# A change to a kernel

A Trainium2 kernel in raw Bass. Each change is traced through the code before it is run; then its result is given, and at the end why.

## The inputs

From the reference program:

~~~python
kernel_name = 'mk_xattn_ffn_d1_seqx_r8_f188b9'
~~~

The reference program's inputs, by name, type and shape:

~~~text
x: float32 [8, 128, 256]
ctx_2048: float32 [8, 128, 256]
L0_xattn_time_decay: float32 [256]
L0_xattn_time_first: float32 [256]
L0_ffn_norm_w: float32 [256]
L0_ffn_gate_w: float32 [32, 256]
L0_ffn_w13: float32 [32, 256, 256]
L0_ffn_w2: float32 [32, 128, 256]
L0_ffn_shared_gate_w: float32 [256, 128]
L0_ffn_shared_up_w: float32 [256, 128]
L0_ffn_shared_down_w: float32 [128, 256]
~~~

## The kernel

This version passes the check below. Parts that the changes do not touch are left out, as marked.

~~~python
import concourse.bass as bass
from concourse import mybir
from contextlib import ExitStack
F32 = mybir.dt.float32
BF16 = mybir.dt.bfloat16
I32 = mybir.dt.int32
U32 = mybir.dt.uint32
ALU = mybir.AluOpType
ACT = mybir.ActivationFunctionType
AX = mybir.AxisListType
P = 128
B, T, C = 8, 128, 256
E, K, F = 32, 4, 128
CAP = 2 * B * T * K // E
HC = C // P
ROWS_E = B * T
LN_EPS, RMS_EPS = 1e-5, 1e-6
EXP_LN = 6
PICKS = B * T * K
RW = C + 2 * K
OUTSIDE = 16384
U_MAX = 60.0
POOL_SUMS = (1, 3, 6)
FIRST = 2
W2L = 4
SHARED_AFTER = 5
WB = 4
def xattn_moe(nc, x, ctx_in, time_decay, time_first, norm_w, gate_w, w13, w2, sh_gate, sh_up, sh_down, out):
    ctx = ExitStack()
    with ctx:
        def sb(name, shape, dt=F32):
            return ctx.enter_context(nc.sbuf_tensor(name, shape, dt))
        def sem(name):
            return ctx.enter_context(nc.semaphore(name))
        rows_in = nc.dram_tensor("rows_in", (E * ROWS_E, RW), F32, kind="Internal").ap()
        rows_out = nc.dram_tensor("rows_out", (PICKS, C), F32, kind="Internal").ap()
        last_rows = nc.dram_tensor("last_rows", (E, C), F32, kind="Internal").ap()
        x_all = sb("x_all", [P, B, C])
        v_all = sb("v_all", [P, B, C])
# ... lines 40 to 55 left out
        iota_e = sb("iota_e", [P, E])
# ... lines 57 to 69 left out
        gwT = sb("gwT", [P, HC, E])
        sgu = sb("sgu", [P, HC, 2, F])
        sdn = sb("sdn", [P, C])
        zeros = sb("zeros", [P, 4 * RW])
        neg_half = sb("neg_half", [P, B])
        st1 = sb("st1", [P, B, 6])
        mv1 = sb("mv1", [P, B, 2])
# ... lines 77 to 81 left out
        S = sb("S", [P, 2, 2, HC, T])
        ND = sb("ND", [P, 2, 2, HC, T])
        ln_den = sb("ln_den", [P, 2, HC, T])
        R0 = sb("R0", [P, 2, HC, T])
        DR = sb("DR", [P, 2, HC, T])
        R = sb("R", [P, 2, HC, T])
        Y = sb("Y", [P, 2, HC, T])
# ... lines 89 to 109 left out
        picked = sb("picked", [P, 2, K, E])
        last_idx = sb("last_idx", [P, 2], I32)
        late_row = sb("late_row", [P, C])
        w13b = [sb(f"w13b{q}", [P, HC, 2, F]) for q in range(WB)]
        w2_all = sb("w2_all", [P, E, C])
        xg = [sb(f"xg{q}", [P, 2, RW]) for q in range(WB)]
        own = sb("own", [P, WB, 2, K])
        owned = sb("owned", [P, WB, 2])
        pick_idx = sb("pick_idx", [P, WB, 2], I32)
        xT = sb("xT", [P, 2, HC, CAP])
        sg = sb("sg", [P, 2, CAP])
        act_t = sb("act_t", [P, 2, CAP])
        sg_all = sb("sg_all", [P, B, T])
        yo = sb("yo", [P, WB, 2, C])
        G = sb("G", [P, B, K, C])
        res = sb("res", [P, B, C])
        part = sb("part", [P, 2, K - 1, C])
        pool_part = sb("pool_part", [P, K - 1, C])
        bank = [ctx.enter_context(nc.psum_tensor(f"bank{i}", [P, 512], F32)) for i in range(8)]
        XT = [bank[j][:, :].rearrange("p (a h t) -> p a h t", a=2, h=HC) for j in range(2)]
        YT = [bank[2 + j][:, 0:C] for j in range(2)]
        NT = [bank[4 + j][:, 0:C].rearrange("p (h t) -> p h t", h=HC) for j in range(2)]
        LG = bank[6][:, 0:E]
        PO = bank[6][:, 64:64 + E]
        TOT = bank[6][:, 128:128 + E]
        SGU = bank[7][:, 0:2 * T].rearrange("p (a t) -> p a t", a=2)
        GWT = bank[7][:, 320:320 + HC * E].rearrange("p (h e) -> p h e", h=HC)
        COLT = bank[7][:, 256:256 + 3 * HC]
        FX = [bank[j][:, :].rearrange("p (h s) -> p h s", h=HC) for j in range(2)]
        FG = [bank[2 + j][:, :].rearrange("p (a s) -> p a s", a=2) for j in range(2)]
        FY = [bank[4 + j][:, :].rearrange("p (a c) -> p a c", a=2) for j in range(2)]
# ... lines 141 to 146 left out
            gu_ready gu_done sh_s sh_a tot_ready big_done beyond_done sh_y sh_b f_xt f_x f_g f_s f_a f_y f_yo tail_part res_ready weighted pool_part_done pool_res_ready""".split()
        s = {n: sem(n) for n in names}
        scattered = [sem(f"scattered{b}") for b in range(B)]
        w_in = [sem(f"w_in{q}") for q in range(WB)]
        w2_in = [sem(f"w2_in{g}") for g in range(W2L)]
        xg_in = [sem(f"xg_in{q}") for q in range(WB)]
        row_out = [sem(f"row_out{q}") for q in range(WB)]
        gathered = [sem(f"gathered{b}") for b in range(B + 1)]
        last_stored = [sem(f"last_stored{q}") for q in range(WB)]
        zeroed = [sem(f"zeroed{a}") for a in range(2)]
        last_in = sem("last_in")
        late_out = sem("late_out")
        out_done = sem("out_done")
        pool_out_done = sem("pool_out_done")
        def run(stages):
            for n in range(min(lag for lag, _ in stages), B + max(lag for lag, _ in stages)):
                for lag, stage in stages:
                    if 0 <= n - lag < B:
                        stage(n - lag, (n - lag) % 2)
        block = ctx.enter_context(nc.Block())
        @block.sync
        def _(sp):
            xv = x.rearrange("b t c -> t b c")
            vv = ctx_in.rearrange("b t c -> t b c")
            for lo, hi, x_in, v_in in ((0, FIRST, "x0_in", "v0_in"), (FIRST, B, "x1_in", "v1_in")):
                sp.dma_start(x_all[:, lo:hi, :], xv[:, lo:hi, :]).then_inc(s[x_in], 16)
                if lo == 0:
                    sp.dma_start(gw[:, :], gate_w).then_inc(s["gw_in"], 16)
                sp.dma_start(v_all[:, lo:hi, :], vv[:, lo:hi, :]).then_inc(s[v_in], 16)
            sp.dma_start(sgu[:, :, 0, :], sh_gate.rearrange("(h p) f -> p h f", p=P)).then_inc(s["sh_in"], 16)
            sp.dma_start(sgu[:, :, 1, :], sh_up.rearrange("(h p) f -> p h f", p=P)).then_inc(s["sh_in"], 16)
            sp.wait_ge(s["zero_set"], 1)
            zv = rows_in.rearrange("(e n) c -> n e c", n=ROWS_E)
            for a in range(2):
                for e in range(0, E, 2):
                    sp.dma_start(zv[a * P:(a + 1) * P, e:e + 2, :],
                                 zeros[:, 0:2 * RW].rearrange("p (e c) -> p e c", e=2)).then_inc(zeroed[a], 16)
            sp.dma_start(sdn[:, :], sh_down).then_inc(s["sdn_in"], 16)
            def load_weights(e, q):
                sp.dma_start(w13b[q][:, :, :, :].rearrange("p h a f -> p h (a f)"),
                             w13[bass.ds(e, 1)].rearrange("o (h p) f -> p (o h) f", p=P)).then_inc(w_in[q], 16)
            def load_rows(e, q):
                sp.dma_start(xg[q][:, :, :],
                             rows_in[bass.ds(e * ROWS_E, CAP), :].rearrange("(a p) c -> p a c", p=P))\
                    .then_inc(xg_in[q], 16)
            def store_last(e, q):
                sp.wait_ge(s["f_yo"], e + 1)
                sp.dma_start(last_rows[bass.ds(e, 1), :], yo[P - 1:P, q, 1, :]).then_inc(last_stored[q], 16)
            for q in range(WB):
                load_weights(q, q)
            n = E // W2L
            for g in range(W2L):
                sp.dma_start(w2_all[:, g * n:(g + 1) * n, :], w2[g * n:(g + 1) * n].rearrange("e p c -> p e c"))\
                    .then_inc(w2_in[g], 16)
            for b in range(B):
                sp.wait_ge(scattered[b], 16 * K)
            for q in range(WB):
                load_rows(q, q)
            def refill(e, q, n, first=False):
                sp.wait_ge(s["f_xt"], e + 1)
                sp.wait_ge(s["own_done"], e + 1)
                load_rows(e + WB, q)
                if not first:
                    sp.wait_ge(s["f_g"], e)
                    load_weights(e - 1 + WB, (q - 1) % WB)
                    store_last(e - 1, (q - 1) % WB)
            for q in range(WB):
                refill(q, q, 0, q == 0)
            with sp.Fori(1, E // WB - 1) as i:
                for q in range(WB):
                    refill(WB * i + q, q, i)
            sp.wait_ge(s["f_g"], E - WB)
            load_weights(E - 1, WB - 1)
            for e in range(E - WB - 1, E):
                store_last(e, e % WB)
            ov = out.rearrange("b t c -> t b c")
            for q in range(WB):
                sp.wait_ge(row_out[q], 32 * E // WB)
            sp.wait_ge(s["fixed"], 1)
            picks = rows_out.rearrange("(b p k) c -> b p k c", b=B, k=K)
            for b in range(B):
                for n, ks in enumerate((slice(0, K),) if b < B - 1 else (slice(0, K // 2), slice(K // 2, K))):
                    sp.dma_start(G[:, b, ks], picks[b, :, ks, :]).then_inc(gathered[b + n], 16)
            mine = [b for b in range(B) if b not in POOL_SUMS]
            for n, b in enumerate(mine):
                sp.wait_ge(s["res_ready"], n + 1)
                sp.dma_start(ov[:, b:b + 1, :], res[:, b:b + 1, :]).then_inc(out_done, 16)
            sp.wait_ge(out_done, 16 * len(mine))
            for q in range(WB):
                sp.wait_ge(last_stored[q], 16 * E // WB)
        @block.gpsimd
        def _(pool):
            pool.memset(zeros[:, :], 0.0).then_inc(s["zero_set"], 1)
            pool.memset(ident[:, :], 0.0).then_inc(s["ident_set"], 1)
            pool.memset(tri[:, :], 1.0).then_inc(s["tri_set"], 1)
            pool.memset(ones[:, :], 1.0).then_inc(s["consts"], 1)
# ... lines 243 to 247 left out
            pool.iota(iota_e[:, :], [[1, E]], base=1, channel_multiplier=0,
                      allow_small_or_imprecise_dtypes=True).then_inc(s["consts"], 1)
            pool.iota(slot0[:, :], [[ROWS_E, E]], base=0, channel_multiplier=0,
                      allow_small_or_imprecise_dtypes=True).then_inc(s["consts"], 1)
            pool.iota(tags[:, :, K:2 * K], [[T * K, B], [1, K]], base=-OUTSIDE, channel_multiplier=K,
                      allow_small_or_imprecise_dtypes=True).then_inc(s["pickno_ready"], 1)
            pool.wait_ge(s["ident_set"], 1)
            pool.affine_select(out=ident[:, :], in_=ident[:, :], compare_op=ALU.not_equal, fill=1.0, base=0,
# ... lines 256 to 260 left out
            for n, (lo, hi) in enumerate(((0, FIRST), (FIRST, B))):
                pool.wait_ge(s["mv1_done"], hi)
                pool.tensor_scalar(ve1[:, lo:hi], mv1[:, lo:hi, 1], LN_EPS, 1.0, ALU.add, ALU.mult).then_inc(s["ve1_done"], 1)
                pool.wait_ge(s["ve1_done"], n + 1)
                pool.tensor_tensor(rstd1[:, lo:hi], ve1[:, lo:hi], neg_half[:, lo:hi], ALU.pow).then_inc(s["rstd1_done"], 1)
            def norm_scales(b, j):
                pool.wait_ge(s["ve2_done"], b + 1)
                pool.tensor_tensor(rs2[:, j, :], ve2[:, j, :], neg_half[:, 0:2], ALU.pow).then_inc(s["rs2_done"], 1)
            def scatter(b, j):
                pool.wait_ge(zeroed[0], 16 * E // 2)
                if b:
                    pool.wait_ge(zeroed[1], 16 * E // 2)
                pool.wait_ge(s["n_ready"], b + 1)
                pool.wait_ge(s["tagged"], b + 1)
# ... lines 275 to 280 left out
            pool.wait_ge(s["slot_max_done"], 1)
            pool.partition_all_reduce(slot_top[:, :], slot_max[:, :], P, bass.bass_isa.ReduceOp.max).then_inc(s["slot_top_done"], 1)
            def scatter_out(e, q):
                pool.wait_ge(s["pick_ready"], e + 1)
                pool.wait_ge(s["f_yo"], e + 1)
                pool.sem_inc(s["held_pool"], 1)
                for a in range(2):
                    pool.indirect_dma_start(rows_out, bass.IndirectOffsetOnAxis(ap=pick_idx[:, q, a:a + 1], axis=0),
                                            yo[:, q, a, :], None, bounds_check=PICKS - 1, oob_is_err=False)\
                        .then_inc(row_out[q], 16)
            pool.wait_ge(s["overflow_done"], 1)
            pool.wait_ge(s["last_all_done"], 2)
            flag = pool.value_load(overflow[0:1, 0:1], min_val=0, max_val=1)
            with pool.Fori(0, E // WB) as i:
                for q in range(WB):
                    scatter_out(WB * i + q, q)
            with pool.If(flag != 0):
                for q in range(WB):
                    pool.wait_ge(last_stored[q], 16 * E // WB)
                for m in range(B * K):
                    pool.tensor_copy(last_idx[:, 0:1], last_all[:, m:m + 1]).then_inc(s["last_set"], 1)
                    pool.tensor_copy(last_idx[:, 1:2], late_all[:, m:m + 1]).then_inc(s["last_set"], 1)
                    pool.wait_ge(s["last_set"], 2 * m + 2)
                    pool.indirect_dma_start(late_row[:, :], None, last_rows,
                                            bass.IndirectOffsetOnAxis(ap=last_idx[:, 0:1], axis=0),
                                            bounds_check=E - 1, oob_is_err=False).then_inc(last_in, 16)
                    pool.wait_ge(last_in, 16 * (m + 1))
                    pool.indirect_dma_start(rows_out, bass.IndirectOffsetOnAxis(ap=last_idx[:, 1:2], axis=0),
# ... lines 309 to 312 left out
            for n, b in enumerate(POOL_SUMS):
                for k in range(K):
# ... lines 315 to 319 left out
                    pool.tensor_tensor(dst, G[:, b, k, :], src, ALU.add)\
                        .then_inc(s["pool_res_ready" if k == K - 1 else "pool_part_done"], 1)
        @block.scalar
        def _(act):
# ... lines 324 to 341 left out
            def exp_k(b, j):
                act.wait_ge(s["nb1_done"], 1 if b < FIRST else 2)
                if b >= 2:
                    act.wait_ge(s["xt_ready"], b - 1)
                act.activation(ek[:, j, :], x_all[:, bass.ds(b, 1), :].rearrange("p o c -> p (o c)"), ACT.Exp,
                               bias=nb1[:, bass.ds(b, 1)], scale=rstd1[:, bass.ds(b, 1)]).then_inc(s["ek_ready"], 1)
# ... lines 348 to 369 left out
            def normed(b, j):
                act.wait_ge(s["nb2_done"], b + 1)
                act.activation(n_row[:, b, 0:C], x1[:, j, :], ACT.Identity, bias=nb2[:, j, 1:2],
                               scale=rs2[:, j, 1:2]).then_inc(s["n_ready"], 1)
            def base(b, j):
                act.wait_ge(s["one_rs2_done"], b + 1)
                act.activation(base_all[:, bass.ds(b, 1), :].rearrange("p o c -> p (o c)"), x1[:, j, :], ACT.Identity,
                               bias=nb2[:, j, 0:1], scale=one_rs2[:, j, :]).then_inc(s["base_ready"], 1)
            def normed_T(b, j):
                act.wait_ge(s["nt_ready"], b + 1)
                if b >= 2:
                    act.wait_ge(s["gu_ready"], b - 1)
                for h in range(HC):
                    act.activation(hT[:, j, h, :], NT[j][:, h, :], ACT.Copy, scale=nw[:, h:h + 1]).then_inc(s["hT_ready"], 1)
            def negative_max(b, j):
                act.wait_ge(s["top_ready"], b + 1)
                if b >= 2:
                    act.wait_ge(s["ew_ready"], b - 1)
                act.activation(nmax[:, j, :], top8[:, j, 0:1], ACT.Copy, scale=-1.0).then_inc(s["nmax_done"], 1)
            def pick_weights(b, j):
                act.wait_ge(s["nmax_done"], b + 1)
                act.activation(ew[:, b, :], top8[:, j, 0:K], ACT.Exp, bias=nmax[:, j, :],
                               accum_out=esum[:, b:b + 1]).then_inc(s["ew_ready"], 1)
            def tag_rows(b, j):
                act.wait_ge(s["expert_ready"], b + 1)
                act.activation(n_row[:, b, C:RW], tags[:, b, :], ACT.Copy).then_inc(s["tagged"], 1)
            def shared_to_sbuf(b, j):
                act.wait_ge(s["gu_ready"], b + 1)
                act.activation(gu_all[:, :, b, :], SGU, ACT.Copy).then_inc(s["gu_done"], 1)
# ... lines 399 to 401 left out
            act.activation(sg_all[:, :, :], gu_all[:, 0], ACT.Silu).then_inc(s["sh_s"], 1)
            def rows_to_sbuf(e, j):
                act.wait_ge(s["f_xt"], e + 1)
                act.wait_ge(s["f_g"], e - 1) if not isinstance(e, int) or e >= 2 else None
                for h in range(HC):
                    act.activation(xT[:, j, h, :], FX[j][:, h, :], ACT.Copy, scale=nw[:, h:h + 1]).then_inc(s["f_x"], 1)
            def silu(e, j):
                act.wait_ge(s["f_g"], e + 1)
                act.wait_ge(s["f_a"], e - 1) if not isinstance(e, int) or e >= 2 else None
                act.activation(sg[:, j, :], FG[j][:, 0, :], ACT.Silu).then_inc(s["f_s"], 1)
            rows_to_sbuf(0, 0)
            for e in range(WB):
                rows_to_sbuf(e + 1, (e + 1) % 2)
                silu(e, e % 2)
            with act.Fori(1, E // WB - 1) as i:
                for q in range(WB):
                    rows_to_sbuf(WB * i + q + 1, (q + 1) % 2)
                    silu(WB * i + q, q % 2)
            for e in range(E - WB, E):
                if e < E - 1:
                    rows_to_sbuf(e + 1, (e + 1) % 2)
                silu(e, e % 2)
# ... lines 424 to 431 left out
            for n, b in enumerate(POOL_SUMS):
                act.wait_ge(s["pool_res_ready"], n + 1)
                act.dma_start(ov[:, b:b + 1, :], res[:, b:b + 1, :]).then_inc(pool_out_done, 16)
            act.wait_ge(pool_out_done, 16 * len(POOL_SUMS))
        @block.vector
        def _(dve):
            def first_shift(n, lo, hi):
                dve.wait_ge(s["mv1_done"], hi)
                dve.wait_ge(s["rstd1_done"], n + 1)
                dve.scalar_tensor_tensor(out=nb1[:, lo:hi], in0=mv1[:, lo:hi, 0], scalar=-1.0, in1=rstd1[:, lo:hi],
                                         op0=ALU.mult, op1=ALU.mult).then_inc(s["nb1_done"], 1)
            def first_stats(lo, hi):
                for b in range(lo, hi):
                    dve.bn_stats(st1[:, b, :], x_all[:, b, :]).then_inc(s["st1_done"], 1)
                dve.wait_ge(s["st1_done"], hi)
                for b in range(lo, hi):
                    dve.bn_aggr(mv1[:, b, :], st1[:, b, :]).then_inc(s["mv1_done"], 1)
# ... lines 449 to 452 left out
            dve.wait_ge(s["tf_clamped"], 1)
            dve.tensor_scalar(low[:, :], tfc[:, :], 0.0, -1.0, ALU.max, ALU.mult).then_inc(s["low_done"], 1)
            first_shift(0, 0, FIRST)
            dve.wait_ge(s["cols_done"], 1)
# ... lines 457 to 463 left out
            def others_stats(b, j):
                if b == 0:
                    dve.wait_ge(s["x1_in"], 16)
                    first_stats(FIRST, B)
            def others_shift(b, j):
                if b == 0:
                    first_shift(1, FIRST, B)
            def times_v(b, j):
                if b in (0, FIRST):
                    dve.wait_ge(s["v1_in" if b else "v0_in"], 16)
                dve.wait_ge(s["ek_ready"], b + 1)
                dve.tensor_tensor(ekv[:, j, :], ek[:, j, :], v_all[:, b, :], ALU.mult).then_inc(s["ekv_ready"], 1)
# ... lines 476 to 500 left out
            def newton_step(b, j):
                dve.wait_ge(s["dr_done"], b + 1)
                if b >= 2:
                    dve.wait_ge(s["y_ready"], b - 1)
                dve.scalar_tensor_tensor(out=R[:, j], in0=DR[:, j], scalar=2.0, in1=R0[:, j],
                                         op0=ALU.add, op1=ALU.mult).then_inc(s["recip_done"], 1)
            def quotient(b, j):
                dve.wait_ge(s["recip_done"], b + 1)
                if b >= 2:
                    dve.wait_ge(s["yt_ready"], b - 1)
                dve.tensor_tensor(Y[:, j], ND[:, j, 1], R[:, j], ALU.mult).then_inc(s["y_ready"], 1)
            def residual(b, j):
                dve.wait_ge(s["yt_ready"], b + 1)
                if b >= 2:
                    dve.wait_ge(s["base_ready"], b - 1)
                dve.tensor_tensor(x1[:, j, :], YT[j], x_all[:, b, :], ALU.add).then_inc(s["x1_ready"], 1)
            def stats(b, j):
                dve.wait_ge(s["x1_ready"], b + 1)
                dve.bn_stats(st2[:, j, :], x1[:, j, :]).then_inc(s["st2_done"], 1)
            def mean_var(b, j):
                dve.wait_ge(s["st2_done"], b + 1)
                if b >= 2:
                    dve.wait_ge(s["nm2_done"], b - 1)
                    dve.wait_ge(s["ve2_done"], b - 1)
                dve.bn_aggr(mv2[:, j, :], st2[:, j, :]).then_inc(s["mv2_done"], 1)
            def variances(b, j):
                dve.wait_ge(s["mv2_done"], b + 1)
                if b >= 2:
                    dve.wait_ge(s["rs2_done"], b - 1)
                dve.scalar_tensor_tensor(out=ve2[:, j, :], in0=var_mul[:, :], scalar=mv2[:, j, 1:2], in1=var_add[:, :],
                                         op0=ALU.mult, op1=ALU.add).then_inc(s["ve2_done"], 1)
            def top_logits(b, j):
                dve.wait_ge(s["lg_ready"], b + 1)
                if b >= 2:
                    dve.wait_ge(s["nmax_done"], b - 1)
                    dve.wait_ge(s["ew_ready"], b - 1)
                dve.max(top8[:, j, :], LG).then_inc(s["top_ready"], 1)
            def top_experts(b, j):
                dve.wait_ge(s["top_ready"], b + 1)
                dve.max_index(idx8[:, j, :], top8[:, j, :], LG).then_inc(s["idx_done"], 1)
            def expert_tags(b, j):
                dve.wait_ge(s["idx_done"], b + 1)
                dve.tensor_scalar(tags[:, b, 0:K], idx8[:, j, 0:K], 1.0, None, ALU.add).then_inc(s["expert_ready"], 1)
            def one_hot(b, j):
                dve.wait_ge(s["expert_ready"], b + 1)
                dve.tensor_tensor(onehot[:, j, :, :], iota_e[:, :].unsqueeze(1).to_broadcast([P, K, E]),
                                  tags[:, b, 0:K].unsqueeze(2).to_broadcast([P, K, E]), ALU.is_equal)\
                    .then_inc(s["onehot_done"], 1)
            def picks_mask(b, j):
                dve.wait_ge(s["onehot_done"], b + 1)
                with nc.allow_low_precision("zeros and ones"):
                    dve.tensor_reduce(mask[:, b, :], onehot[:, j, :, :].rearrange("p k e -> p e k"), AX.X, ALU.add)\
                        .then_inc(s["mask_ready"], 1)
            def next_slots(b, j):
                dve.wait_ge(s["pos_ready"], b + 1)
                dve.tensor_tensor(slots[:, j, :], PO, slot0[:, :], ALU.add).then_inc(s["slots_done"], 1)
            def picked_slots(b, j):
                dve.wait_ge(s["slots_done"], b + 1)
                dve.tensor_tensor(picked[:, j], onehot[:, j, :, :], slots[:, j, :].unsqueeze(1).to_broadcast([P, K, E]),
                                  ALU.mult).then_inc(s["picked_done"], 1)
            def slot_numbers(b, j):
                dve.wait_ge(s["picked_done"], b + 1)
                with nc.allow_low_precision("row numbers are whole numbers below 2^15"):
                    dve.tensor_reduce(slot_all[:, b, :], picked[:, j], AX.X, ALU.add).then_inc(s["slot_ready"], 1)
# ... lines 565 to 567 left out
            dve.wait_ge(s["sh_s"], 1)
            dve.tensor_tensor(sg_all[:, :, :], sg_all[:, :, :], gu_all[:, 1], ALU.mult).then_inc(s["sh_a"], 1)
            dve.wait_ge(s["tot_ready"], 1)
            dve.tensor_scalar(big[:, :], TOT, CAP / 2 + 0.5, None, ALU.is_gt).then_inc(s["big_done"], 1)
            for c in range(B // 2):
                dve.wait_ge(s["sh_y"], c + 1)
# ... lines 574 to 584 left out
            dve.scalar_tensor_tensor(out=beyond[:, :, :], in0=tags[:, :, 0:K], scalar=float(-ROWS_E),
                                     in1=slot_all[:, :, :], op0=ALU.mult, op1=ALU.add).then_inc(s["beyond_done"], 1)
            dve.wait_ge(s["beyond_done"], 1)
            dve.tensor_reduce(slot_max[:, :], beyond[:, :, :].rearrange("p b k -> p (b k)"), AX.X, ALU.max)\
# ... lines 589 to 597 left out
            dve.wait_ge(s["slot_top_done"], 1)
            dve.tensor_scalar(overflow[:, :], slot_top[:, :], float(CAP - ROWS_E), None, ALU.is_ge)\
                .then_inc(s["overflow_done"], 1)
            def picks_of_slots(e, q, n):
                dve.wait_ge(xg_in[q], 16 * (n + 1))
                if not isinstance(e, int) or e >= WB:
                    dve.wait_ge(row_out[q], 32 * n)
                dve.scalar_tensor_tensor(out=own[:, q], in0=xg[q][:, :, C:C + K], scalar=iota_e[:, bass.ds(e, 1)],
                                         in1=xg[q][:, :, C + K:RW], op0=ALU.is_equal, op1=ALU.mult)\
                    .then_inc(s["own_done"], 1)
                dve.wait_ge(s["own_done"], e + 1)
                dve.tensor_reduce(owned[:, q], own[:, q], AX.X, ALU.add).then_inc(s["owned_done"], 1)
                dve.wait_ge(s["owned_done"], e + 1)
                dve.tensor_scalar(pick_idx[:, q, :], owned[:, q], float(OUTSIDE), None, ALU.add)\
                    .then_inc(s["pick_ready"], 1)
            def gated(e, j):
                dve.wait_ge(s["f_s"], e + 1)
                dve.wait_ge(s["f_y"], e - 1) if not isinstance(e, int) or e >= 2 else None
                dve.tensor_tensor(act_t[:, j, :], sg[:, j, :], FG[j][:, 1, :], ALU.mult).then_inc(s["f_a"], 1)
            def rows_out_to_sbuf(e, q, n):
                dve.wait_ge(s["f_y"], e + 1)
                if not isinstance(e, int) or e >= WB:
                    dve.wait_ge(row_out[q], 32 * n)
                    dve.wait_ge(last_stored[q], 16 * n)
                dve.tensor_copy(yo[:, q, :, :], FY[q % 2]).then_inc(s["f_yo"], 1)
            for e in range(WB):
                picks_of_slots(e, e, 0)
                gated(e, e % 2)
                if e:
                    rows_out_to_sbuf(e - 1, e - 1, 0)
            with dve.Fori(1, E // WB - 1) as i:
                for q in range(WB):
                    picks_of_slots(WB * i + q, q, i)
                    gated(WB * i + q, q % 2)
                    rows_out_to_sbuf(WB * i + q - 1, (q - 1) % WB, i - (q == 0))
            for e in range(E - WB, E):
                picks_of_slots(e, e % WB, e // WB)
                gated(e, e % 2)
                rows_out_to_sbuf(e - 1, (e - 1) % WB, (e - 1) // WB)
            rows_out_to_sbuf(E - 1, WB - 1, E // WB - 1)
            dve.wait_ge(s["sh_b"], B // 2)
            dve.wait_ge(s["w_done"], 1)
            mine = [b for b in range(B) if b not in POOL_SUMS]
            for n, b in enumerate(mine):
                dve.wait_ge(gathered[b], 16)
                for k in range(K):
# ... lines 644 to 649 left out
                    dve.scalar_tensor_tensor(out=dst, in0=G[:, b, k, :], scalar=w_all[:, b, k:k + 1], in1=src,
                                             op0=ALU.mult, op1=ALU.add)\
                        .then_inc(s["res_ready" if k == K - 1 else "tail_part"], 1)
        @block.tensor
        def _(pe):
            pe.wait_ge(s["ident_set"], 2)
            pe.wait_ge(s["col_in"], 48)
            nc.tensor.transpose(COLT, rows6[:, :], ident[0:3 * HC, 0:3 * HC]).then_inc(s["colT_ready"], 1)
            pe.wait_ge(s["gw_in"], 16)
            pe.wait_ge(s["cols6_done"], 1)
            for h in range(HC):
                last = nc.tensor.transpose(GWT[:, h, :], gw[:, h * P:(h + 1) * P], ident[0:E, 0:E])
            last.then_inc(s["gwT_ready"], 1)
            pe.wait_ge(s["gwT_done"], 1)
            pe.wait_ge(s["tri_set"], 2)
            pe.wait_ge(s["consts"], 9)
            def to_channels(b, j):
# ... lines 667 to 670 left out
                for a, src in enumerate((ek, ekv)):
                    for h in range(HC):
                        last = nc.tensor.transpose(XT[j][:, a, h, :], src[:, j, h * P:(h + 1) * P], ident[:, :])
                last.then_inc(s["xt_ready"], 1)
            def to_tokens(b, j):
                pe.wait_ge(s["y_ready"], b + 1)
                if b >= 2:
                    pe.wait_ge(s["x1_ready"], b - 1)
                for h in range(HC):
                    last = nc.tensor.transpose(YT[j][:, h * P:(h + 1) * P], Y[:, j, h, :], ident[:, :])
                last.then_inc(s["yt_ready"], 1)
            def normed_to_channels(b, j):
                pe.wait_ge(s["n_ready"], b + 1)
                if b >= 2:
                    pe.wait_ge(s["hT_ready"], HC * (b - 1))
                for h in range(HC):
                    last = nc.tensor.transpose(NT[j][:, h, :], n_row[:, b, h * P:(h + 1) * P], ident[:, :])
                last.then_inc(s["nt_ready"], 1)
            def logits(b, j):
# ... lines 690 to 693 left out
                for h in range(HC):
                    last = nc.tensor.matmul(LG, hT[:, j, h, :], gwT[:, h, :], start=(h == 0), stop=(h == HC - 1))
                last.then_inc(s["lg_ready"], 1)
            def positions(b, j):
                pe.wait_ge(s["mask_ready"], b + 1)
# ... lines 699 to 701 left out
                for earlier in range(b):
                    last = nc.tensor.matmul(PO, ones[:, :], mask[:, earlier, :], start=False, stop=(earlier == b - 1))
                last.then_inc(s["pos_ready"], 1)
            def shared_up(b, j):
                if b == 0:
# ... lines 707 to 709 left out
                for a in range(2):
                    for h in range(HC):
                        last = nc.tensor.matmul(SGU[:, a, :], sgu[:, h, a, :], hT[:, j, h, :],
                                                start=(h == 0), stop=(h == HC - 1))
                last.then_inc(s["gu_ready"], 1)
            run([(3, shared_up), (2, normed_to_channels), (1, to_tokens), (3, positions), (-1, to_channels), (2, logits)])
            pe.wait_ge(s["slots_done"], B)
            for b in range(B):
                last = nc.tensor.matmul(TOT, ones[:, :], mask[:, b, :], start=(b == 0), stop=(b == B - 1))
            last.then_inc(s["tot_ready"], 1)
            pe.wait_ge(s["sh_a"], 1)
            pe.wait_ge(scattered[SHARED_AFTER], 16 * K)
            pe.wait_ge(s["sdn_in"], 16)
            for c in range(B // 2):
                if c >= 2:
                    pe.wait_ge(s["sh_b"], c - 1)
                for a in range(2):
                    last = nc.tensor.matmul(FY[c % 2][:, a, :], sg_all[:, 2 * c + a, :], sdn[:, :], start=True, stop=True)
                last.then_inc(s["sh_y"], 1)
            for j in range(2):
                for a in range(2):
                    nc.tensor.matmul(FG[j][:, a, :], sg_all[:, a, :], sdn[:, :], start=True, stop=True)
            pe.wait_ge(s["nd_done"], 2 * B)
            pe.wait_ge(s["big_done"], 1)
            def rows_to_channels(e, q, n):
                pe.wait_ge(xg_in[q], 16 * (n + 1))
                if not isinstance(e, int) or e >= 2:
                    pe.wait_ge(s["f_x"], 2 * e - 2)
                for h in range(HC):
                    for a in range(2):
                        last = nc.tensor.transpose(FX[q % 2][:, h, a * P:(a + 1) * P], xg[q][:, a, h * P:(h + 1) * P],
                                                   ident[:, :])
                last.then_inc(s["f_xt"], 1)
            def gate_up_half(q, a, cols):
                for h in range(HC):
                    last = nc.tensor.matmul(FG[q % 2][:, a, cols], w13b[q][:, h, a, :], xT[:, q % 2, h, cols],
                                            start=(h == 0), stop=(h == HC - 1))
                return last
            def gate_up(e, q, n, second):
                pe.wait_ge(w_in[q], 16 * (n + 1))
                pe.wait_ge(s["f_x"], 2 * e + 2)
                if not isinstance(e, int) or e >= 2:
                    pe.wait_ge(s["f_a"], e - 1)
                with pe.If(second != 0):
                    for a in range(2):
                        gate_up_half(q, a, slice(P, 2 * P))
                for a in range(2):
                    last = gate_up_half(q, a, slice(0, P))
                last.then_inc(s["f_g"], 1)
            def down_half(e, q, a):
                return nc.tensor.matmul(FY[q % 2][:, a, :], act_t[:, q % 2, a * P:(a + 1) * P],
                                        w2_all[:, bass.ds(e, 1), :].rearrange("p o c -> p (o c)"), start=True, stop=True)
            def down(e, q, second):
                pe.wait_ge(s["f_a"], e + 1)
                if not isinstance(e, int) or e >= 2:
                    pe.wait_ge(s["f_yo"], e - 1)
                with pe.If(second != 0):
                    down_half(e, q, 1)
                down_half(e, q, 0).then_inc(s["f_y"], 1)
            for g in range(W2L):
                pe.wait_ge(w2_in[g], 16)
            second = {}
            rows_to_channels(0, 0, 0)
            for e in range(E + 1):
                if e + 1 < E:
                    rows_to_channels(e + 1, (e + 1) % WB, (e + 1) // WB)
                if e < E:
                    second[e] = pe.value_load(big[0:1, e:e + 1], min_val=0, max_val=1)
                    gate_up(e, e % WB, e // WB, second[e])
                if e:
                    down(e - 1, (e - 1) % WB, second.pop(e - 1))
_INS = ['x', 'ctx_2048', 'L0_xattn_time_decay', 'L0_xattn_time_first', 'L0_ffn_norm_w', 'L0_ffn_gate_w',
        'L0_ffn_w13', 'L0_ffn_w2', 'L0_ffn_shared_gate_w', 'L0_ffn_shared_up_w', 'L0_ffn_shared_down_w']
def kernel(**inputs):
    import numpy as _np
    import concourse.bacc as _bacc
    from concourse import mybir as _mybir
    from concourse.bass_utils import run_bass_kernel_spmd as _run
    nc = _bacc.Bacc("TRN2", target_bir_lowering=False, num_devices=1)
    arrays, args = {}, []
    for name in _INS:
        a = _np.ascontiguousarray(inputs[name])
        arrays[f"in_{name}_dram"] = a
        args.append(nc.dram_tensor(f"in_{name}_dram", a.shape, _mybir.dt.from_np(a.dtype), kind="ExternalInput").ap())
    args.append(nc.dram_tensor("out_dram", (B, T, C), _mybir.dt.float32, kind="ExternalOutput").ap())
    xattn_moe(nc, *args)
    r = _run(nc, [arrays], core_ids=[0])
    return r.results[0]["out_dram"]
~~~

## The check

Each version is built for the chip and then run in the instruction-level simulator with its race detector on. The run must end, and the outputs must be finite and agree with the reference within bounds. A version can fail by a data race, a semaphore race, a deadlock, NaN or inf, wrong values, a read of memory that it has not written, or a refusal by the build. The simulator fills memory that was never written with NaN and refuses most reads of bytes that still belong to an earlier tile.

## Change 1, to the kernel above

~~~diff
--- before.py
+++ after.py
@@ -23,8 +23,11 @@
 POOL_SUMS = (1, 3, 6)
 FIRST = 2
 W2L = 4
+W13L = 8
+EARLY = 6
+XB = 6
 SHARED_AFTER = 5
-WB = 4
+YB = 4
 def xattn_moe(nc, x, ctx_in, time_decay, time_first, norm_w, gate_w, w13, w2, sh_gate, sh_up, sh_down, out):
     ctx = ExitStack()
     with ctx:
@@ -70,7 +73,6 @@
         gwT = sb("gwT", [P, HC, E])
         sgu = sb("sgu", [P, HC, 2, F])
         sdn = sb("sdn", [P, C])
-        zeros = sb("zeros", [P, 4 * RW])
         neg_half = sb("neg_half", [P, B])
         st1 = sb("st1", [P, B, 6])
         mv1 = sb("mv1", [P, B, 2])
@@ -110,21 +112,26 @@
         picked = sb("picked", [P, 2, K, E])
         last_idx = sb("last_idx", [P, 2], I32)
         late_row = sb("late_row", [P, C])
-        w13b = [sb(f"w13b{q}", [P, HC, 2, F]) for q in range(WB)]
+        w13_all = sb("w13_all", [P, E, HC, 2, F])
+        w13_flat = w13_all[:, :, :, :, :].rearrange("p e h a f -> p (e h a f)")
         w2_all = sb("w2_all", [P, E, C])
-        xg = [sb(f"xg{q}", [P, 2, RW]) for q in range(WB)]
-        own = sb("own", [P, WB, 2, K])
-        owned = sb("owned", [P, WB, 2])
-        pick_idx = sb("pick_idx", [P, WB, 2], I32)
+        xg = [sb(f"xg{q}", [P, 2, RW]) for q in range(XB)]
+        own = sb("own", [P, YB, 2, K])
+        owned = sb("owned", [P, YB, 2])
+        pick_idx = sb("pick_idx", [P, YB, 2], I32)
         xT = sb("xT", [P, 2, HC, CAP])
+        zeros = xT[:, :, :, :].rearrange("p j h s -> p (j h s)")[:, 0:2 * RW]
         sg = sb("sg", [P, 2, CAP])
         act_t = sb("act_t", [P, 2, CAP])
         sg_all = sb("sg_all", [P, B, T])
-        yo = sb("yo", [P, WB, 2, C])
-        G = sb("G", [P, B, K, C])
-        res = sb("res", [P, B, C])
-        part = sb("part", [P, 2, K - 1, C])
-        pool_part = sb("pool_part", [P, K - 1, C])
+        yo = v_all[:, :, :].rearrange("p (q a) c -> p q a c", a=2)
+        G = w13_flat[:, 0:B * K * C].rearrange("p (b k c) -> p b k c", b=B, k=K)
+        at = B * K * C
+        res = w13_flat[:, at:at + B * C].rearrange("p (b c) -> p b c", b=B)
+        at += B * C
+        part = w13_flat[:, at:at + 2 * (K - 1) * C].rearrange("p (n k c) -> p n k c", n=2, k=K - 1)
+        at += 2 * (K - 1) * C
+        pool_part = w13_flat[:, at:at + (K - 1) * C].rearrange("p (k c) -> p k c", k=K - 1)
         bank = [ctx.enter_context(nc.psum_tensor(f"bank{i}", [P, 512], F32)) for i in range(8)]
         XT = [bank[j][:, :].rearrange("p (a h t) -> p a h t", a=2, h=HC) for j in range(2)]
         YT = [bank[2 + j][:, 0:C] for j in range(2)]
@@ -147,12 +154,12 @@
             gu_ready gu_done sh_s sh_a tot_ready big_done beyond_done sh_y sh_b f_xt f_x f_g f_s f_a f_y f_yo tail_part res_ready weighted pool_part_done pool_res_ready""".split()
         s = {n: sem(n) for n in names}
         scattered = [sem(f"scattered{b}") for b in range(B)]
-        w_in = [sem(f"w_in{q}") for q in range(WB)]
+        w13_in = [sem(f"w13_in{g}") for g in range(W13L)]
         w2_in = [sem(f"w2_in{g}") for g in range(W2L)]
-        xg_in = [sem(f"xg_in{q}") for q in range(WB)]
-        row_out = [sem(f"row_out{q}") for q in range(WB)]
+        xg_in = [sem(f"xg_in{q}") for q in range(XB)]
+        row_out = [sem(f"row_out{q}") for q in range(YB)]
         gathered = [sem(f"gathered{b}") for b in range(B + 1)]
-        last_stored = [sem(f"last_stored{q}") for q in range(WB)]
+        last_stored = [sem(f"last_stored{q}") for q in range(YB)]
         zeroed = [sem(f"zeroed{a}") for a in range(2)]
         last_in = sem("last_in")
         late_out = sem("late_out")
@@ -175,53 +182,51 @@
                 sp.dma_start(v_all[:, lo:hi, :], vv[:, lo:hi, :]).then_inc(s[v_in], 16)
             sp.dma_start(sgu[:, :, 0, :], sh_gate.rearrange("(h p) f -> p h f", p=P)).then_inc(s["sh_in"], 16)
             sp.dma_start(sgu[:, :, 1, :], sh_up.rearrange("(h p) f -> p h f", p=P)).then_inc(s["sh_in"], 16)
+            n = E // W13L
+            m = E // W2L
+            def load_w13(g):
+                sp.dma_start(w13_all[:, g * n:(g + 1) * n].rearrange("p e h a f -> p (e h) (a f)"),
+                             w13[g * n:(g + 1) * n].rearrange("e (h p) f -> p (e h) f", p=P)).then_inc(w13_in[g], 16)
+            def load_w2(g):
+                sp.dma_start(w2_all[:, g * m:(g + 1) * m, :], w2[g * m:(g + 1) * m].rearrange("e p c -> p e c"))\
+                    .then_inc(w2_in[g], 16)
             sp.wait_ge(s["zero_set"], 1)
             zv = rows_in.rearrange("(e n) c -> n e c", n=ROWS_E)
             for a in range(2):
                 for e in range(0, E, 2):
                     sp.dma_start(zv[a * P:(a + 1) * P, e:e + 2, :],
-                                 zeros[:, 0:2 * RW].rearrange("p (e c) -> p e c", e=2)).then_inc(zeroed[a], 16)
+                                 zeros.rearrange("p (e c) -> p e c", e=2)).then_inc(zeroed[a], 16)
             sp.dma_start(sdn[:, :], sh_down).then_inc(s["sdn_in"], 16)
-            def load_weights(e, q):
-                sp.dma_start(w13b[q][:, :, :, :].rearrange("p h a f -> p h (a f)"),
-                             w13[bass.ds(e, 1)].rearrange("o (h p) f -> p (o h) f", p=P)).then_inc(w_in[q], 16)
-            def load_rows(e, q):
-                sp.dma_start(xg[q][:, :, :],
-                             rows_in[bass.ds(e * ROWS_E, CAP), :].rearrange("(a p) c -> p a c", p=P))\
-                    .then_inc(xg_in[q], 16)
-            def store_last(e, q):
+            for g in range(EARLY):
+                load_w13(g)
+                if g % 2 == 0:
+                    load_w2(g // 2)
+            def load_rows(e):
+                sp.dma_start(xg[e % XB][:, :, :],
+                             rows_in[e * ROWS_E:e * ROWS_E + CAP, :].rearrange("(a p) c -> p a c", p=P))\
+                    .then_inc(xg_in[e % XB], 16)
+            def store_last(e):
                 sp.wait_ge(s["f_yo"], e + 1)
-                sp.dma_start(last_rows[bass.ds(e, 1), :], yo[P - 1:P, q, 1, :]).then_inc(last_stored[q], 16)
-            for q in range(WB):
-                load_weights(q, q)
-            n = E // W2L
-            for g in range(W2L):
-                sp.dma_start(w2_all[:, g * n:(g + 1) * n, :], w2[g * n:(g + 1) * n].rearrange("e p c -> p e c"))\
-                    .then_inc(w2_in[g], 16)
+                sp.dma_start(last_rows[e:e + 1, :], yo[P - 1:P, e % YB, 1, :]).then_inc(last_stored[e % YB], 16)
             for b in range(B):
                 sp.wait_ge(scattered[b], 16 * K)
-            for q in range(WB):
-                load_rows(q, q)
-            def refill(e, q, n, first=False):
-                sp.wait_ge(s["f_xt"], e + 1)
-                sp.wait_ge(s["own_done"], e + 1)
-                load_rows(e + WB, q)
-                if not first:
-                    sp.wait_ge(s["f_g"], e)
-                    load_weights(e - 1 + WB, (q - 1) % WB)
-                    store_last(e - 1, (q - 1) % WB)
-            for q in range(WB):
-                refill(q, q, 0, q == 0)
-            with sp.Fori(1, E // WB - 1) as i:
-                for q in range(WB):
-                    refill(WB * i + q, q, i)
-            sp.wait_ge(s["f_g"], E - WB)
-            load_weights(E - 1, WB - 1)
-            for e in range(E - WB - 1, E):
-                store_last(e, e % WB)
+            for e in range(XB):
+                load_rows(e)
+            for e in range(E):
+                if e + XB < E:
+                    sp.wait_ge(s["f_xt"], e + 1)
+                    sp.wait_ge(s["own_done"], e + 1)
+                    load_rows(e + XB)
+                if e % 2 == 0 and EARLY + e // 2 < W13L:
+                    load_w13(EARLY + e // 2)
+                    if (EARLY + e // 2) % 2 == 0:
+                        load_w2((EARLY + e // 2) // 2)
+                if e:
+                    store_last(e - 1)
+            store_last(E - 1)
             ov = out.rearrange("b t c -> t b c")
-            for q in range(WB):
-                sp.wait_ge(row_out[q], 32 * E // WB)
+            for q in range(YB):
+                sp.wait_ge(row_out[q], 32 * E // YB)
             sp.wait_ge(s["fixed"], 1)
             picks = rows_out.rearrange("(b p k) c -> b p k c", b=B, k=K)
             for b in range(B):
@@ -232,11 +237,11 @@
                 sp.wait_ge(s["res_ready"], n + 1)
                 sp.dma_start(ov[:, b:b + 1, :], res[:, b:b + 1, :]).then_inc(out_done, 16)
             sp.wait_ge(out_done, 16 * len(mine))
-            for q in range(WB):
-                sp.wait_ge(last_stored[q], 16 * E // WB)
+            for q in range(YB):
+                sp.wait_ge(last_stored[q], 16 * E // YB)
         @block.gpsimd
         def _(pool):
-            pool.memset(zeros[:, :], 0.0).then_inc(s["zero_set"], 1)
+            pool.memset(zeros, 0.0).then_inc(s["zero_set"], 1)
             pool.memset(ident[:, :], 0.0).then_inc(s["ident_set"], 1)
             pool.memset(tri[:, :], 1.0).then_inc(s["tri_set"], 1)
             pool.memset(ones[:, :], 1.0).then_inc(s["consts"], 1)
@@ -291,12 +296,11 @@
             pool.wait_ge(s["overflow_done"], 1)
             pool.wait_ge(s["last_all_done"], 2)
             flag = pool.value_load(overflow[0:1, 0:1], min_val=0, max_val=1)
-            with pool.Fori(0, E // WB) as i:
-                for q in range(WB):
-                    scatter_out(WB * i + q, q)
+            for e in range(E):
+                scatter_out(e, e % YB)
             with pool.If(flag != 0):
-                for q in range(WB):
-                    pool.wait_ge(last_stored[q], 16 * E // WB)
+                for q in range(YB):
+                    pool.wait_ge(last_stored[q], 16 * E // YB)
                 for m in range(B * K):
                     pool.tensor_copy(last_idx[:, 0:1], last_all[:, m:m + 1]).then_inc(s["last_set"], 1)
                     pool.tensor_copy(last_idx[:, 1:2], late_all[:, m:m + 1]).then_inc(s["last_set"], 1)
@@ -402,22 +406,15 @@
             act.activation(sg_all[:, :, :], gu_all[:, 0], ACT.Silu).then_inc(s["sh_s"], 1)
             def rows_to_sbuf(e, j):
                 act.wait_ge(s["f_xt"], e + 1)
-                act.wait_ge(s["f_g"], e - 1) if not isinstance(e, int) or e >= 2 else None
+                act.wait_ge(s["f_g"], e - 1) if e >= 2 else None
                 for h in range(HC):
                     act.activation(xT[:, j, h, :], FX[j][:, h, :], ACT.Copy, scale=nw[:, h:h + 1]).then_inc(s["f_x"], 1)
             def silu(e, j):
                 act.wait_ge(s["f_g"], e + 1)
-                act.wait_ge(s["f_a"], e - 1) if not isinstance(e, int) or e >= 2 else None
+                act.wait_ge(s["f_a"], e - 1) if e >= 2 else None
                 act.activation(sg[:, j, :], FG[j][:, 0, :], ACT.Silu).then_inc(s["f_s"], 1)
             rows_to_sbuf(0, 0)
-            for e in range(WB):
-                rows_to_sbuf(e + 1, (e + 1) % 2)
-                silu(e, e % 2)
-            with act.Fori(1, E // WB - 1) as i:
-                for q in range(WB):
-                    rows_to_sbuf(WB * i + q + 1, (q + 1) % 2)
-                    silu(WB * i + q, q % 2)
-            for e in range(E - WB, E):
+            for e in range(E):
                 if e < E - 1:
                     rows_to_sbuf(e + 1, (e + 1) % 2)
                 silu(e, e % 2)
@@ -598,12 +595,13 @@
             dve.wait_ge(s["slot_top_done"], 1)
             dve.tensor_scalar(overflow[:, :], slot_top[:, :], float(CAP - ROWS_E), None, ALU.is_ge)\
                 .then_inc(s["overflow_done"], 1)
-            def picks_of_slots(e, q, n):
-                dve.wait_ge(xg_in[q], 16 * (n + 1))
-                if not isinstance(e, int) or e >= WB:
-                    dve.wait_ge(row_out[q], 32 * n)
-                dve.scalar_tensor_tensor(out=own[:, q], in0=xg[q][:, :, C:C + K], scalar=iota_e[:, bass.ds(e, 1)],
-                                         in1=xg[q][:, :, C + K:RW], op0=ALU.is_equal, op1=ALU.mult)\
+            def picks_of_slots(e):
+                rows, q = xg[e % XB], e % YB
+                dve.wait_ge(xg_in[e % XB], 16 * (e // XB + 1))
+                if e >= YB:
+                    dve.wait_ge(row_out[q], 32 * (e // YB))
+                dve.scalar_tensor_tensor(out=own[:, q], in0=rows[:, :, C:C + K], scalar=iota_e[:, e:e + 1],
+                                         in1=rows[:, :, C + K:RW], op0=ALU.is_equal, op1=ALU.mult)\
                     .then_inc(s["own_done"], 1)
                 dve.wait_ge(s["own_done"], e + 1)
                 dve.tensor_reduce(owned[:, q], own[:, q], AX.X, ALU.add).then_inc(s["owned_done"], 1)
@@ -612,29 +610,20 @@
                     .then_inc(s["pick_ready"], 1)
             def gated(e, j):
                 dve.wait_ge(s["f_s"], e + 1)
-                dve.wait_ge(s["f_y"], e - 1) if not isinstance(e, int) or e >= 2 else None
+                dve.wait_ge(s["f_y"], e - 1) if e >= 2 else None
                 dve.tensor_tensor(act_t[:, j, :], sg[:, j, :], FG[j][:, 1, :], ALU.mult).then_inc(s["f_a"], 1)
             def rows_out_to_sbuf(e, q, n):
                 dve.wait_ge(s["f_y"], e + 1)
-                if not isinstance(e, int) or e >= WB:
+                if e >= YB:
                     dve.wait_ge(row_out[q], 32 * n)
                     dve.wait_ge(last_stored[q], 16 * n)
                 dve.tensor_copy(yo[:, q, :, :], FY[q % 2]).then_inc(s["f_yo"], 1)
-            for e in range(WB):
-                picks_of_slots(e, e, 0)
+            for e in range(E):
+                picks_of_slots(e)
                 gated(e, e % 2)
                 if e:
-                    rows_out_to_sbuf(e - 1, e - 1, 0)
-            with dve.Fori(1, E // WB - 1) as i:
-                for q in range(WB):
-                    picks_of_slots(WB * i + q, q, i)
-                    gated(WB * i + q, q % 2)
-                    rows_out_to_sbuf(WB * i + q - 1, (q - 1) % WB, i - (q == 0))
-            for e in range(E - WB, E):
-                picks_of_slots(e, e % WB, e // WB)
-                gated(e, e % 2)
-                rows_out_to_sbuf(e - 1, (e - 1) % WB, (e - 1) // WB)
-            rows_out_to_sbuf(E - 1, WB - 1, E // WB - 1)
+                    rows_out_to_sbuf(e - 1, (e - 1) % YB, (e - 1) // YB)
+            rows_out_to_sbuf(E - 1, YB - 1, E // YB - 1)
             dve.wait_ge(s["sh_b"], B // 2)
             dve.wait_ge(s["w_done"], 1)
             mine = [b for b in range(B) if b not in POOL_SUMS]
@@ -731,53 +720,53 @@
                     nc.tensor.matmul(FG[j][:, a, :], sg_all[:, a, :], sdn[:, :], start=True, stop=True)
             pe.wait_ge(s["nd_done"], 2 * B)
             pe.wait_ge(s["big_done"], 1)
-            def rows_to_channels(e, q, n):
-                pe.wait_ge(xg_in[q], 16 * (n + 1))
-                if not isinstance(e, int) or e >= 2:
+            def rows_to_channels(e, j):
+                pe.wait_ge(xg_in[e % XB], 16 * (e // XB + 1))
+                if e >= 2:
                     pe.wait_ge(s["f_x"], 2 * e - 2)
                 for h in range(HC):
                     for a in range(2):
-                        last = nc.tensor.transpose(FX[q % 2][:, h, a * P:(a + 1) * P], xg[q][:, a, h * P:(h + 1) * P],
+                        last = nc.tensor.transpose(FX[j][:, h, a * P:(a + 1) * P], xg[e % XB][:, a, h * P:(h + 1) * P],
                                                    ident[:, :])
                 last.then_inc(s["f_xt"], 1)
-            def gate_up_half(q, a, cols):
-                for h in range(HC):
-                    last = nc.tensor.matmul(FG[q % 2][:, a, cols], w13b[q][:, h, a, :], xT[:, q % 2, h, cols],
+            def gate_up_half(e, j, a, cols):
+                for h in range(HC):
+                    last = nc.tensor.matmul(FG[j][:, a, cols], w13_all[:, e, h, a, :], xT[:, j, h, cols],
                                             start=(h == 0), stop=(h == HC - 1))
                 return last
-            def gate_up(e, q, n, second):
-                pe.wait_ge(w_in[q], 16 * (n + 1))
+            def gate_up(e, j, second):
+                pe.wait_ge(w13_in[e // (E // W13L)], 16)
                 pe.wait_ge(s["f_x"], 2 * e + 2)
-                if not isinstance(e, int) or e >= 2:
+                if e >= 2:
                     pe.wait_ge(s["f_a"], e - 1)
                 with pe.If(second != 0):
                     for a in range(2):
-                        gate_up_half(q, a, slice(P, 2 * P))
+                        gate_up_half(e, j, a, slice(P, 2 * P))
                 for a in range(2):
-                    last = gate_up_half(q, a, slice(0, P))
+                    last = gate_up_half(e, j, a, slice(0, P))
                 last.then_inc(s["f_g"], 1)
-            def down_half(e, q, a):
-                return nc.tensor.matmul(FY[q % 2][:, a, :], act_t[:, q % 2, a * P:(a + 1) * P],
-                                        w2_all[:, bass.ds(e, 1), :].rearrange("p o c -> p (o c)"), start=True, stop=True)
-            def down(e, q, second):
+            def down_half(e, j, a):
+                return nc.tensor.matmul(FY[j][:, a, :], act_t[:, j, a * P:(a + 1) * P], w2_all[:, e, :],
+                                        start=True, stop=True)
+            def down(e, j, second):
                 pe.wait_ge(s["f_a"], e + 1)
-                if not isinstance(e, int) or e >= 2:
+                if e >= 2:
                     pe.wait_ge(s["f_yo"], e - 1)
                 with pe.If(second != 0):
-                    down_half(e, q, 1)
-                down_half(e, q, 0).then_inc(s["f_y"], 1)
+                    down_half(e, j, 1)
+                down_half(e, j, 0).then_inc(s["f_y"], 1)
             for g in range(W2L):
                 pe.wait_ge(w2_in[g], 16)
             second = {}
-            rows_to_channels(0, 0, 0)
+            rows_to_channels(0, 0)
             for e in range(E + 1):
                 if e + 1 < E:
-                    rows_to_channels(e + 1, (e + 1) % WB, (e + 1) // WB)
+                    rows_to_channels(e + 1, (e + 1) % 2)
                 if e < E:
                     second[e] = pe.value_load(big[0:1, e:e + 1], min_val=0, max_val=1)
-                    gate_up(e, e % WB, e // WB, second[e])
+                    gate_up(e, e % 2, second[e])
                 if e:
-                    down(e - 1, (e - 1) % WB, second.pop(e - 1))
+                    down(e - 1, (e - 1) % 2, second.pop(e - 1))
 _INS = ['x', 'ctx_2048', 'L0_xattn_time_decay', 'L0_xattn_time_first', 'L0_ffn_norm_w', 'L0_ffn_gate_w',
         'L0_ffn_w13', 'L0_ffn_w2', 'L0_ffn_shared_gate_w', 'L0_ffn_shared_up_w', 'L0_ffn_shared_down_w']
 def kernel(**inputs):
~~~

### Trace

1. The hunks, in order.
- Constants: `W13L = 8`, `EARLY = 6`, `XB = 6`; `WB = 4` becomes `YB = 4`.
- `zeros` loses its own tensor and becomes the first 2·RW = 528 floats of `xT`.
- `w13b` (4 slots) becomes the resident `w13_all`. `xg` grows from 4 to 6 slots. `own`, `owned` and `pick_idx` keep 4.
- `yo` becomes a view of `v_all`. `G`, `res`, `part` and `pool_part` become views of `w13_flat`.
- Semaphores: `w_in[4]` becomes `w13_in[8]`; `xg_in` has 6; `row_out` and `last_stored` keep 4.
- Sync queue: `load_w13` is issued early for six groups and `load_w2` for three. The rest are issued inside the expert loop, along with `load_rows` and `store_last`.
- GpSimd: the memset takes the view, and the scatter loop is unrolled.
- ScalarE and VectorE: loops unrolled; `picks_of_slots` indexes `xg[e % XB]`.
- TensorE: `gate_up` waits `w13_in[e // 4]`; `j` replaces `q % 2`.

2. Space per partition. Added: `w13_all` 32·512·4 = 65536 B and two `xg` slots 4224 B, 69760 B in all. Removed: `w13b` 8192, `zeros` 4224, `yo` 8192, `G` 32768, `res` 8192, `part` 6144, `pool_part` 3072, 70784 B in all. The total falls by 1024 B, so no new space refusal arises.

3. View bounds. `xT` holds 2·2·256 = 1024 floats and `zeros` takes 528. `w13_flat` holds 16384 floats: `G` 0–8191, `res` to 10239, `part` to 11775, `pool_part` to 12543. `v_all` is 8·256 floats, and `yo` is 4·2·256, the same. All lie inside their tensors.

4. Can ScalarE write `xT` while zeroing DMAs still read it? The Trainium skill (DMA: Bandwidth & Descriptors) says a DMA's data is known to have landed only at the full semaphore count. `scatter` waits `zeroed[0]` at 16·16, and `zeroed[1]` for b ≥ 1. The sync queue waits every `scattered[b]` before `load_rows`. Then `xg_in`, TensorE's `f_xt` and ScalarE's wait on `f_xt` follow. The chain covers all 32 zeroing DMAs.

5. Can `yo` overwrite `v_all` too soon? `times_v` reads `v_all` on VectorE, after `v0_in` or `v1_in`. Its completions raise `ekv_ready`, and everything downstream (quotients, scatters, expert rows) precedes `f_y`, on which `rows_out_to_sbuf` waits. The printed lines order the reads before the first `yo` write. Parts of the attention code are left out, so an unseen use of `v_all` is not judged.

6. Can `G`, `res` or the partial sums overwrite weights still in use? The sync queue issues the `G` loads only after `row_out[q]` reaches 32·32/4 = 256 for four slots. Each scatter follows `f_yo`, which follows `f_y`, which follows `down`, itself after `gate_up`. VectorE's last `rows_out_to_sbuf` waits `f_y` ≥ 32 before any tail sum. The aliasing is ordered.

7. Weight load shapes. `n = 4`, `m = 8`. The source "e (h p) f -> p (e h) f" merges e with h: the e stride equals HC times the h stride, since C = 2·P. One call gives 8 blocks of 256 floats per partition, and the destination view has the same 8 × 256. Do the closures pick up a later `n`? The names `n, ks` and `n, b` are rebound only after the expert loop, and the last load is at e = 2. The values stay 4 and 8.

8. Which loads are issued where? The early loop gives g = 0..5: w13 groups 0–5, and w2 groups 0, 1, 2 from g = 0, 2, 4. The remaining ones come from the expert loop: e = 0 gives `load_w13(6)` and `load_w2(3)`; e = 2 gives `load_w13(7)`; e = 4 gives 8 < 8, false. Every group is issued once in the text.

9. Is w2 group 3 reached in time? Sync queue, after `load_rows(0..5)`, at e = 0: since 0 + 6 < 32,
`sp.wait_ge(s["f_xt"], e + 1)` requires `f_xt` ≥ 1, and
`sp.wait_ge(s["own_done"], e + 1)` requires `own_done` ≥ 1. Only then come `load_rows(6)`, `load_w13(6)` and `load_w2(3)`.

10. Who raises `f_xt`? The printed increment is `last.then_inc(s["f_xt"], 1)` in `rows_to_channels` on TensorE. Its first call is `rows_to_channels(0, 0)`, and just before it on the same engine stands the unchanged
`for g in range(W2L): pe.wait_ge(w2_in[g], 16)`.
That loop runs g = 0, 1, 2, 3. Groups 0–2 reach 16 from the early loads. `w2_in[3]` is 0, and its only increment is in `load_w2(3)`.

11. Could another path break the circle? `own_done` can reach 1 on VectorE from `xg_in[0]` alone, so that wait is satisfiable. `f_xt` is not: it needs TensorE past the `w2_in[3]` wait, TensorE needs the sync queue past `f_xt` ≥ 1, and the sync program is a single sequence, so `load_w2(3)` cannot overtake its wait. In the earlier version all four w2 loads were issued before any `f_xt` wait. The left-out TensorE lines belong to attention and routing stages and give no printed `f_xt` increment.

12. The remaining counts. `xg` refill: `load_rows(6)` reuses slot 0 after both readers of expert 0, and `xg_in[0]` is awaited at 16·(6//6 + 1) = 32, consistent. At e = 31, slot 1 is awaited at 16·6 = 96: experts 1, 7, 13, 19, 25, 31 give six loads. `row_out[q]` at 32·(e // 4) matches two scatters per expert. `w13_in[6]` and `w13_in[7]` are first needed at experts 24 and 28. None of these is reached.

13. Weighing. The slot counts and aliased buffers close on printed waits. The circular wait among sync `f_xt` ≥ 1, TensorE `w2_in[3]` ≥ 16 and the not yet issued `load_w2(3)` holds on every schedule and comes before the first expert's transposes. Attention, routing and the shared expert should finish, after which the expert stage is expected to stop with TensorE and the sync queue waiting on each other. The forecast is a deadlock.

Verdict before the run: it deadlocks (chance of passing: 3 in 100).

### Result

The version deadlocked.

~~~text
DeadlockException: Deadlock detected!
simulate(): machine quiescent with 19 timeline(s) still parked — deadlock:
  core 0 I-117: parked on SemWait { wait: SyncWait { sync_type: semaphore, id: 186, ant_name: Some("f_xt"), wait_mode: sem_ge_imm, wait_value: Some(1), wait_reg: None }, receive_overhead_ns: 0 }
  core 0 I-1474: parked on SemWait { wait: SyncWait { sync_type: semaphore, id: 186, ant_name: Some("f_xt"), wait_mode: sem_ge_imm, wait_value: Some(1), wait_reg: None }, receive_overhead_ns: 8 }
  core 0 I-2175: parked on SemWait { wait: SyncWait { sync_type: semaphore, id: 189, ant_name: Some("f_s"), wait_mode: sem_ge_imm, wait_value: Some(1), wait_reg: None }, receive_overhead_ns: 7 }
[cut]
~~~

## Trying a fix

Steps 9 to 11 found it: the two lines parked on `f_xt` at 1 fit the sync queue and ScalarE, the `f_s` line VectorE; the rest is cut. TensorE must wait for each `w2_in` group only at its first use, in `down`, as `gate_up` does for `w13_in`.

~~~diff
--- before.py
+++ after.py
@@ -750,4 +750,5 @@
                                         start=True, stop=True)
             def down(e, j, second):
+                pe.wait_ge(w2_in[e // (E // W2L)], 16)
                 pe.wait_ge(s["f_a"], e + 1)
                 if e >= 2:
@@ -756,6 +757,4 @@
                     down_half(e, j, 1)
                 down_half(e, j, 0).then_inc(s["f_y"], 1)
-            for g in range(W2L):
-                pe.wait_ge(w2_in[g], 16)
             second = {}
             rows_to_channels(0, 0)
~~~

`rows_to_channels(0, 0)` no longer waits on `w2_in[3]`, so `f_xt` reaches 1 and the sync queue issues `load_w2(3)`, first needed by expert 24. The index e // 8 covers groups 0 to 3, and both halves of `down` stand after the wait. No space is added. The risk left is a race on the aliased `xT`, `v_all` or `w13_all` that the deadlock hid; the printed waits order those, so a pass is likely. Chance of passing: 87 in 100.

The patched version passed the check.

The run confirms that the expert stage now ends with correct values; the patched version was not run on a chip. The patch cures the fault and keeps the late loads. "TensorE must wait for each `w2_in` group only at its first use" is too strong: issuing `load_w2(3)` with the early loads would also break the circle, but take back part of the change. "The printed waits order those" says too much for `v_all`: the order there rests partly on left-out attention lines. No other printed place needs mending.

## Why change 1 failed

The rule, from the code: one engine's stream may not wait on an increment that stands, in another stream, behind a wait for an increment which the first stream makes only later. Before the change the same wait loop was harmless, because the sync queue issued all four w2 loads ahead of any `f_xt` wait. A chip would hang too; the Trainium skill's page on debugging hangs names unsatisfiable semaphore waits as a cause (not run).

The trace in hindsight. The forecast was right. Steps 8 to 11 decided it, and they hold. The recounts agree: 70784 B removed against 69760 B added, and six loads of slot 1, giving 96. Steps 4, 5, 11 and 13 partly rested on left-out lines, step 4 on those of `scatter`. Step 11 places the left-out TensorE lines in attention and routing only, but those of `shared_up` belong to the shared expert; its circle does not depend on that. The patched version, which differs only in TensorE's `w2_in` waits, settles within the simulator the doubts about the aliased `yo`, `G` and `zeros`.

To carry over. When loads move from before a loop to inside it behind a progress wait, check that no consumer still waits for any of the moved loads before it makes the increments which that progress wait needs.
